# A change to a kernel

A Trainium2 kernel in Tile. Each change is traced through the code before it is run; then its result is given, and at the end why.

## The kernel

This version passes the check below. Parts that the changes do not touch are left out, as marked.

~~~python
import math
from contextlib import ExitStack
import concourse.bass as bass
import concourse.tile as tile
from concourse import mybir
from concourse.bass import ts
from concourse.masks import make_identity
from concourse._compat import with_exitstack
F32 = mybir.dt.float32
U32 = mybir.dt.uint32
U8 = mybir.dt.uint8
AF = mybir.ActivationFunctionType
ALU = mybir.AluOpType
AX = mybir.AxisListType
P = 128
# ... lines 16 to 18 left out
@with_exitstack
def kernel_body(
    ctx: ExitStack,
    tc: tile.TileContext,
    x: bass.AP,
    mem: bass.AP,
    mask: bass.AP,
    w_t: bass.AP,
    ar_t: bass.AP,
    lb: bass.AP,
    out: bass.AP,
):
    nc = tc.nc
    B, S, D = x.shape
    M = mem.shape[1]
    O = w_t.shape[1]
    ER = lb.shape[0]
    E = ar_t.shape[1] - ER
    R = ER // E
    KD = D // P
    HB = 512
    NH = O // HB
    NT = B * S // P
    TPB = S // P
    QD = D // 4
    NB = 32
    xf = x.rearrange("b s d -> (b s) d")
    of = out.rearrange("b s d -> (b s) d")
    memf = mem.rearrange("b m d -> (b m) d")
    NP = NT // 2
    NQ = NP // 2
    PPB = TPB // 2
    KH = KD // 2
    HK = KH // 2
    HH = HB // 2
    const = ctx.enter_context(tc.tile_pool(name="const", bufs=1))
    xpool = ctx.enter_context(tc.tile_pool(name="xpool", bufs=5))
    ring = ctx.enter_context(tc.tile_pool(name="ring", bufs=6))
# ... lines 57 to 63 stand in the diff
    ps_pp = ctx.enter_context(tc.tile_pool(name="ps_pp", bufs=6, space=bass.MemoryType.PSUM))
    mm, tt = nc.tensor.matmul, nc.vector.tensor_tensor
    def bank_of(name: str):
        return ps_pp.tile([P, HB], F32, tag="pp", name=name)
    def load_blocked(dst, rows):
        v = rows.rearrange("(t i) d -> i t d", i=NB)
        for q in range(4):
            nc.sync.dma_start(
                out=dst[q * NB : (q + 1) * NB], in_=v[:, :, q * QD : (q + 1) * QD]
            )
    def transpose_blocked(dst, src):
        nc.vector.transpose(
            dst.rearrange("p k (t i) -> p t k i", i=NB),
            src.rearrange("p t (k i) -> p t k i", i=NB),
        )
    xts, xss, mems = {}, {}, {}
    def load_xs(u: int):
        xss[u] = []
        for r in range(2):
            xs = ring.tile([P, 4, QD], F32, tag="ring", name=f"xs_{u}_{r}")
            load_blocked(xs, xf[(2 * u + r) * P : (2 * u + r + 1) * P, :])
            xss[u].append(xs)
    def load_xt(u: int):
        xts[u] = xpool.tile([P, 2, D], F32, tag="xt", name=f"xt_{u}")
        v = xf[2 * u * P : (2 * u + 2) * P, :].rearrange("(j p) d -> p j d", p=P)
        for r in (0, 1) if u < 2 else (slice(0, 2),):
            nc.sync.dma_start(out=xts[u][:, r, :], in_=v[:, r, :])
    def load_mem(b: int, halves=(0, 1)):
        if b not in mems:
            mems[b] = memp.tile([2 * M, D], F32, tag="mem", name=f"mem_{b}")
        for h in halves:
            nc.sync.dma_start(out=mems[b][h * M : (h + 1) * M, :], in_=mem[b])
    art_sb = const.tile([P, KD, ER + E], F32, name="art_sb")
    art_v = ar_t.rearrange("(q k i) c -> q i k c", q=4, i=NB)
    wt_v = w_t.rearrange("(q k i) o -> q i k o", q=4, i=NB)
    blk = {}
    def load_w(kh: int, oh: int):
        w = const.tile([P, KH, HB], F32, name=f"w{kh + 1}{oh + 1}")
        for q in range(4):
            nc.sync.dma_start(
                out=w[q * NB : (q + 1) * NB, :, :],
                in_=wt_v[q][:, kh * KH : (kh + 1) * KH, ts(oh, HB)],
            )
        blk[kh + 1, oh + 1] = w
    load_xt(0)
    load_mem(0, (0,))
    mask_u8 = const.tile([P, B, M], U8, name="mask_u8")
    nc.sync.dma_start(
        out=mask_u8.rearrange("p b m -> p (b m)"),
        in_=mask.rearrange("b m -> (b m)").partition_broadcast(P),
    )
    load_mem(0, (1,))
    for q in range(4):
        nc.sync.dma_start(out=art_sb[q * NB : (q + 1) * NB, :, :], in_=art_v[q])
    load_xt(1)
    load_w(0, 0)
    load_w(1, 1)
    load_w(0, 1)
    lb_sb = const.tile([ER, O], F32, name="lb_sb")
    nc.sync.dma_start(out=lb_sb, in_=lb)
    load_w(1, 0)
    load_xs(2)
    load_xt(2)
    ident = const.tile([P, P], F32, name="ident")
    make_identity(nc, ident)
    eps_sb = const.tile([P, 2], F32, name="eps_sb")
    nc.gpsimd.memset(eps_sb[:, 0:1], EPS)
    nc.gpsimd.memset(eps_sb[:, 1:2], EPS * D)
    iota_e = const.tile([P, 2, E], F32, name="iota_e")
    for e in range(E):
        nc.gpsimd.memset(iota_e[:, :, e : e + 1], float(e))
    biases, valids = {}, {}
    def mask_bias(b: int):
        biases[b] = memp.tile([P, M], F32, tag="bias", name=f"bias_{b}")
        nc.vector.tensor_copy(biases[b], mask_u8[:, b, :])
        valids[b] = memp.tile([P, 1], F32, tag="valid", name=f"valid_{b}")
        nc.vector.tensor_reduce(valids[b], biases[b], AX.X, ALU.max)
        nc.vector.tensor_scalar(biases[b], biases[b], NEG, -NEG, ALU.mult, ALU.add)
    def keep_warm(count: int, src):
        idle = bank_of("idle")
        n = src.shape[-1]
        for _ in range(count):
            mm(idle[:, :n], ident, src, start=True, stop=True)
    def row_stats(mv, src, name: str, parts: int = P):
        st = small.tile([P, D // HB, 6], F32, tag="st", name=f"st_{name}")
        for c in range(D // HB):
# ... lines 150 to 174 stand in the diff
        stds[u] = small.tile([P, 2, 1], F32, tag="std_att", name=f"std_att{u}")
        nc.scalar.activation(
# ... lines 177 to 189 stand in the diff
        nc.vector.tensor_scalar(
            mc[:M].rearrange("p (k q i) -> p k q i", q=4, i=NB) if chunks else mc[:M],
            blocked(m[:M]) if chunks else m[:M],
            mcs[b, "mv"][:M, 0:1],
            None,
            ALU.subtract,
        )
        return mc
    def void_mem(b: int):
# ... lines 199 to 205 stand in the diff
        nc.scalar.copy(mt, tr)
        mem_ts[b, chunks] = mt
    def send_mem(b: int):
        mc = centre_mem(b, False)
        mcs[b] = dram.tile([M, D], F32, tag="md", name=f"md_{b}", bufs=2)
        nc.sync.dma_start(out=mcs[b], in_=mc[:M])
        void_mem(b)
        msr = ring.tile([P, D], F32, tag="ring", name=f"ms_{b}")
        ms = msr[:, : M // NB * QD].rearrange("p (t c) -> p t c", c=QD)
# ... lines 215 to 221 stand in the diff
    def transpose_pe(parts, src, name: str):
        for c in range(2):
            v = bank_of(f"tr_{name}_{c}").rearrange("p (k i) -> p k i", i=P)
            for k in range(KH):
                nc.tensor.transpose(v[:, k, :], src[:, ts(c * KH + k, P)], ident)
            nc.scalar.copy(parts[c], v)
    def xT_tile(u: int, r: int):
        t = ring.tile([P, KD, P], F32, tag="ring", name=f"xT_{u}_{r}")
        x_ts.setdefault(u, []).append(t)
        return t
    def att_turn_pe(u: int, r: int):
        t = xT_tile(u, r)
        transpose_pe((t[:, :KH, :], t[:, KH:, :]), xts[u][:, r, :], f"x{u}_{r}")
    def att_turn(u: int):
        for r in range(2):
            transpose_blocked(xT_tile(u, r), xss[u][r])
    def att_scores(u: int):
        mt = mem_ts[u // PPB, u > 1]
        sct = ps_at.tile([2 * M, P], F32, tag="at", name=f"sct_{u}")
        for k in range(KD):
            for r in range(2):
                mm(
# ... lines 244 to 250 stand in the diff
        nc.vector.reciprocal(sts[u], stds.pop(u))
    def att_sc(u: int):
        sc = ps_at.tile([P, 2, M], F32, tag="at", name=f"sc_{u}")
        nc.tensor.transpose(sc.rearrange("p j m -> p (j m)"), scs.pop(u), ident)
        scs[u] = sc
    def att_exp(u: int):
        b, rstd, sc = u // PPB, sts.pop(u), scs.pop(u)
        s = small.tile([P, 2, M], F32, tag="s", name=f"s_{u}")
        for r in range(2):
            nc.vector.scalar_tensor_tensor(
                s[:, r, :], sc[:, r, :], rstd[:, r, :], biases[b], ALU.mult, ALU.add
            )
        mx = small.tile([P, 2], F32, tag="mx", name=f"mx_{u}")
        nc.vector.tensor_reduce(mx, s, AX.X, ALU.max, negate=True)
        den = small.tile([P, 2], F32, tag="den", name=f"den_{u}")
        for r in range(2):
            nc.scalar.activation(
                s[:, r, :], s[:, r, :], AF.Exp, bias=mx[:, r : r + 1],
                accum_out=den[:, r : r + 1],
            )
        ps[u] = s, den
    def att_divide(u: int):
        s, den = ps[u]
        rden = small.tile([P, 2], F32, tag="rden", name=f"rden_{u}")
        nc.vector.reciprocal(rden, den)
        tt(s, s, rden.unsqueeze(2).to_broadcast([P, 2, M]), ALU.mult)
        ps[u] = s
# ... lines 278 to 284 stand in the diff
        for c in range(NH):
            for r in range(2):
                ro = bank_of(f"ro_{u}_{c}_{r}")
                rows = slice(r * M, (r + 1) * M)
                mm(ro, pts[u][rows, :], m[rows, ts(c, HB)], start=True, stop=True)
                ros[u, c, r] = ro
    def att_add_tile(u: int, r: int):
        for c in range(NH):
            add(u, ros.pop((u, c, r)), r, c)
    def att_add(u: int):
        for r in range(2):
            att_add_tile(u, r)
    nst = {}
    def norm_stats(u: int, r: int, at_once: bool = True):
        mv = small.tile([P, 2], F32, tag=f"mv_ffn{r}", name=f"mv_ffn{u}_{r}")
        row_stats(mv, xts[u][:, r, :], f"ffn{u}_{r}")
        nst[u, r] = mv
        if at_once:
            norm_std(u, r)
    def norm_std(u: int, r: int):
        mv = nst[u, r]
        std = small.tile([P, 1], F32, tag=f"std_ffn{r}", name=f"std_ffn{u}_{r}")
        nc.scalar.activation(std, mv[:, 1:2], AF.Sqrt, bias=eps_sb[:, 0:1])
        nst[u, r] = mv, std
    def norm_rows(u: int, r: int, here: bool):
        mv, std = nst.pop((u, r))
        rstd = small.tile([P, 1], F32, tag=f"rstd_ffn{r}", name=f"rstd_ffn{u}_{r}")
        nc.vector.reciprocal(rstd, std)
        h = ring.tile([P, D], F32, tag="ring", name=f"h_{u}_{r}")
        hss.setdefault(u, []).append(h)
        if here:
            nc.vector.tensor_scalar(
                h.rearrange("p (k q i) -> p k q i", q=4, i=NB), blocked(xts[u][:, r, :]),
                mv[:, 0:1], rstd, ALU.subtract, ALU.mult,
            )
            return
        nmr = small.tile([P, 1], F32, tag=f"nmr{r}", name=f"nmr{u}_{r}")
        nc.vector.scalar_tensor_tensor(nmr, mv[:, 0:1], -1.0, rstd, ALU.mult, ALU.mult)
        nc.scalar.activation(h, xts[u][:, r, :], AF.Identity, bias=nmr, scale=rstd)
    def norm_send(u: int):
        hds[u] = dram.tile([2 * P, D], F32, tag="hd", name=f"hd_{u}")
        hs_in, hss[u] = hss[u], []
        for r in range(2):
            nc.sync.dma_start(out=hds[u][r * P : (r + 1) * P, :], in_=hs_in[r])
        for r in range(2):
# ... lines 330 to 336 stand in the diff
    def rt_turn_pe(u: int, r: int):
        if r == 0:
            h_tiles(u)
        transpose_pe((has[u][:, r], hbs[u][:, r]), hss[u][r], f"h{u}_{r}")
    def rt_turn_tile(u: int, r: int):
        if r == 0:
            h_tiles(u)
        half = KH * NB
        for t, c in ((has[u], 0), (hbs[u], half)):
            transpose_blocked(t[:, r], hss[u][r][:, :, c : c + half])
    def rt_turn(u: int):
# ... lines 348 to 360 stand in the diff
        idx = small.tile([P, 2, 8], U32, tag="idx", name=f"idx_{u}")
        for r in range(2):
            nc.vector.max(top[:, r, :], axl[:, r, ER : ER + E])
        dl = small.tile([P, 2, 1], F32, tag="dl", name=f"dl_{u}")
        tt(dl, top[:, :, 1:2], top[:, :, 0:1], ALU.subtract)
        e2 = small.tile([P, 2, 1], F32, tag="e2", name=f"e2_{u}")
        nc.scalar.activation(e2, dl, AF.Exp)
        for r in range(2):
            nc.vector.max_index(idx[:, r, :], top[:, r, :], axl[:, r, ER : ER + E])
        idf = small.tile([P, 2, 2], F32, tag="idf", name=f"idf_{u}")
        nc.vector.tensor_copy(idf, idx[:, :, 0:2])
        we = small.tile([P, 2, E], F32, tag="we", name=f"we_{u}")
        we2 = small.tile([P, 2, E], F32, tag="we2", name=f"we2_{u}")
        for t, i in ((we, 0), (we2, 1)):
            tt(t, iota_e, idf[:, :, i : i + 1].to_broadcast([P, 2, E]), ALU.is_equal)
        w1 = small.tile([P, 2, 1], F32, tag="w1", name=f"w1_{u}")
        nc.vector.tensor_scalar(w1, e2, 1.0, None, ALU.add)
        nc.vector.reciprocal(w1, w1)
        w2 = small.tile([P, 2, 1], F32, tag="w2", name=f"w2_{u}")
        tt(w2, w1, e2, ALU.mult)
        for t, w in ((we, w1), (we2, w2)):
            tt(t, t, w.to_broadcast([P, 2, E]), ALU.mult)
        tt(we, we, we2, ALU.add)
        for r in range(2):
            ax_e = axl[:, r, :ER].rearrange("p (e r) -> p e r", r=R)
            tt(ax_e, ax_e, we[:, r, :].unsqueeze(2).to_broadcast([P, E, R]), ALU.mult)
    def rt_turn_low_rank(u: int):
        axl = axls.pop(u)
# ... lines 389 to 395 stand in the diff
        def one():
            tt(s1, a21, a22, ALU.add)
            tt(s2, s1, a11, ALU.subtract)
        def two():
            tt(s4, a12, s2, ALU.subtract)
# ... lines 401 to 414 stand in the diff
    def weight_sums(*todo):
        for k in range(KH):
            for o, x1, x2, op in todo:
                tt(o[:, k, :], x1[:, k, :], x2[:, k, :], op)
    quarters = {}
    def quarter(w, i: int, j: int):
        return w[:, i * HK : (i + 1) * HK, j * HH : (j + 1) * HH]
    def quarter_sums(name: str, w):
        b11, b12, b21, b22 = [quarter(w, i, j) for i in (0, 1) for j in (0, 1)]
        q2, q3, q4 = [
            const.tile([P, HK, HH], F32, name=f"{name}_{i}") for i in (2, 3, 4)
        ]
        tt(q3, b22, b12, ALU.subtract)
        tt(q2, q3, b11, ALU.add)
        tt(b12, b12, b11, ALU.subtract)
        tt(q4, b21, q2, ALU.subtract)
        quarters[name] = b11, b21, b22, b12, q2, q3, q4
    def add(u: int, bank, r: int, c: int):
        xc = xts[u][:, r, ts(c, HB)]
        tt(xc, bank, xc, ALU.add)
    def lora(u: int, bank, r: int, c0: int, n: int):
        mm(bank, axwts[u][:, r, :], lb_sb[:, c0 : c0 + n], start=False, stop=True,
# ... lines 437 to 460 stand in the diff
        b5, chain = pps[u]
        if i == 5:
            add(u, b5, 1, 1)
# ... lines 464 to 537 stand in the diff
            out=of[(2 * u + r) * P : (2 * u + r + 1) * P, cols], in_=xts[u][:, r, cols]
        )
    def start():
        keep_warm(8, ident)
        for r in range(2):
            x_stats_vector(0, r)
            att_turn_pe(0, r)
        keep_warm(5, ident)
        turn_mem_pe(0, False)
        mask_bias(0)
        x_std(0)
        void_mem(0)
        keep_warm(2, ident)
        att_rstd(0)
        att_scores(0)
        att_sc(0)
        att_exp(0)
        x_stats_vector(1, 0)
        att_turn_pe(1, 0)
        att_divide(0)
        att_turn_p(0)
        att_readout(0)
        x_stats_vector(1, 1)
        x_std(1)
        att_turn_pe(1, 1)
        att_add_tile(0, 0)
        norm_stats(0, 0)
        att_add_tile(0, 1)
        norm_rows(0, 0, True)
        norm_stats(0, 1)
        att_scores(1)
        keep_warm(2, w11[:, 0, :])
        rt_turn_pe(0, 0)
        norm_rows(0, 1, True)
        att_rstd(1)
        att_sc(1)
        att_exp(1)
        product(0, 1)
        rt_turn_pe(0, 1)
        att_divide(1)
        att_turn_p(1)
        rt_low_rank(0)
        nc.scalar.mul(lb_sb, lb_sb, SCALING)
        product_add(0, 1)
        rt_sums(0)
        att_readout(1)
        weight_sums((t3, w22, w12, ALU.subtract), (t2, t3, w11, ALU.add))
        product(0, 6)
        rt_top(0)
        product_add(0, 6)
        rt_turn_low_rank(0)
        weight_sums((t1, w12, w11, ALU.subtract))
        product(0, 7)
        att_add_tile(1, 0)
        product_add(0, 7)
        norm_stats(1, 0)
        att_add_tile(1, 1)
        norm_rows(1, 0, True)
        norm_stats(1, 1)
        product(0, 5)
        product(0, 8)
        product_add(0, 5)
# ... lines 600 to 602 left out
        product(1, 1)
        product_add(0, 8)
        rt_turn_pe(1, 1)
        x_stats(2)
        att_turn(2)
        product_add(1, 1)
        rt_low_rank(1)
        rt_sums(1)
        att_scores(2)
        load_xs(3)
        load_xt(3)
        load_mem(1)
        product(1, 6, lambda: att_sc(2))
        att_rstd(2)
        att_exp(2)
        att_turn(3)
        rt_top(1)
        product_add(1, 6)
        att_divide(2)
        product(1, 5, lambda: att_turn_p(2), 2)
        rt_turn_low_rank(1)
        weight_sums((t4, w21, t2, ALU.subtract))
        product_add(1, 5)
        product(1, 7)
        product_add(1, 7)
        att_readout(2)
        product(1, 8)
        att_add(2)
        product_add(1, 8)
    def norm(u: int):
        for r in range(2):
            norm_rows(u, r, False)
        norm_send(u)
    def first_joint():
        end = joint_plain(3, 0)
        x_stats(3)
        for r in range(2):
            norm_stats(2, r)
        norm(2)
        end()
        att_scores(3)
        end = joint_plain(3, 1, lambda: att_sc(3))
        att_rstd(3)
        att_exp(3)
        end()
        att_divide(3)
        load_xs(4)
        load_xt(4)
        end = joint_plain(2, 0, lambda: att_turn_p(3), 1)
        mask_bias(1)
        send_mem(1)
        end()
        att_readout(3)
        end = joint_plain(2, 1)
        att_add(3)
        rt_turn(2)
        end()
        for r in range(2):
            norm_stats(3, r)
# ... lines 662 to 787 stand in the diff
                store(p, 1)
        pending.append(last)
    engines = mybir.EngineType
    with tc.manual_schedule(engines={engines.PE, engines.DVE, engines.Activation, engines.SP}):
        start()
        first_joint()
        for q in range(1, NQ):
            quad(2 * q)
        pending.pop()()
_OUT_SHAPE = (8, 1024, 1024)
def kernel(**inputs):
    import numpy as _np
    import concourse.bacc as _bacc
    import concourse.tile as _tile
    from concourse import mybir as _mybir
    from concourse.bass_utils import run_bass_kernel_spmd as _run
    lora_a = _np.asarray(inputs["L0_ffn_lora_A"])
    lora_b = _np.asarray(inputs["L0_ffn_lora_B"])
    n_e, n_r, d_in = lora_a.shape
    router = _np.asarray(inputs["L0_ffn_router_w"])
    laid_out = {
        "x": _np.asarray(inputs["x"]),
        "ctx": _np.asarray(inputs["ctx_2048"]),
        "mask": _np.asarray(inputs["mask_BxS2_bk0"]),
        "w_t": _np.asarray(inputs["L0_ffn_weight"]).T,
        "ar_t": _np.concatenate([lora_a.reshape(n_e * n_r, d_in), router], axis=0).T,
        "lb": lora_b.transpose(0, 2, 1).reshape(n_e * n_r, lora_b.shape[1]),
    }
    nc = _bacc.Bacc("TRN2", target_bir_lowering=False, num_devices=1)
    arrays, args = {}, []
    for name, a in laid_out.items():
        a = _np.ascontiguousarray(a)
        arrays[f"in_{name}_dram"] = a
        args.append(
            nc.dram_tensor(
                f"in_{name}_dram", a.shape, _mybir.dt.from_np(a.dtype), kind="ExternalInput"
            ).ap()
        )
    args.append(
# ... lines 827 to 832 left out
~~~

## The check

Each version is built for the chip and then run in the instruction-level simulator with its race detector on. The run must end, and the outputs must be finite and agree with the reference within bounds. A version can fail by a data race, a semaphore race, a deadlock, NaN or inf, wrong values, a read of memory that it has not written, or a refusal by the build. The simulator fills memory that was never written with NaN and refuses most reads of bytes that still belong to an earlier tile. Tile gives a tile its slot at its first write; tiles of one tag take their slots in the order in which the code first writes them, while other ready work may be reordered; a deadlock over slots is found when the kernel is built. The race detector takes semaphore waits and drains, with what follows from them, as order. Queue order serves between TensorE's matmuls and transposes, except in the row-tile case below; on another engine it does not order a compute instruction's write after an earlier compute instruction's read, whatever the distance. It also counts as data races, when nothing orders them, two engines on one PSUM bank and 32-partition quadrant, reads included; two matmuls from different row tiles of one tiling mode into one bank and quadrant; and two Pool instructions in which different Q7 cores both read or both write the same 16 partitions, the cores being counted from each operand's start partition. A wait on an engine's compute instruction covers its earlier compute instructions. Most reads of SBUF or PSUM bytes last written under another tensor's name are refused, padding included.

## Change 1, to the kernel above

~~~diff
--- before.py
+++ after.py
@@ -57,7 +57,7 @@
     turned = ctx.enter_context(tc.tile_pool(name="turned", bufs=2))
     sums = ctx.enter_context(tc.tile_pool(name="sums", bufs=1))
     memp = ctx.enter_context(tc.tile_pool(name="memp", bufs=2))
-    small = ctx.enter_context(tc.tile_pool(name="small", bufs=2))
+    small = ctx.enter_context(tc.tile_pool(name="small", bufs=1))
     dram = ctx.enter_context(tc.tile_pool(name="dram", bufs=3, space=bass.MemoryType.DRAM))
     ps_at = ctx.enter_context(tc.tile_pool(name="ps_at", bufs=1, space=bass.MemoryType.PSUM))
     ps_rt = ctx.enter_context(tc.tile_pool(name="ps_rt", bufs=1, space=bass.MemoryType.PSUM))
@@ -150,25 +150,35 @@
             nc.vector.bn_stats(st[:parts, c, :], src[:, ts(c, HB)])
         nc.vector.bn_aggr(mv, st[:parts])
     sts, stds = {}, {}
-    def x_stats(u: int):
+    def x_sums(u: int):
         sm = small.tile([P, 2, 1], F32, tag="sm", name=f"sm_{u}")
         nm = small.tile([P, 2, 1], F32, tag="nm", name=f"nm_{u}")
+        for r in range(2):
+            nc.scalar.activation(
+                nowhere, xts[u][:, r, :], AF.Identity, accum_out=sm[:, r, :]
+            )
+        nc.scalar.mul(nm, sm, -1.0 / D)
+        stds[u] = nm
+    def x_squares(u: int):
         ss = small.tile([P, 2, 1], F32, tag="ss", name=f"ss_{u}")
         for r in range(2):
             nc.scalar.activation(
-                junk, xts[u][:, r, :], AF.Identity, accum_out=sm[:, r, :]
-            )
-        nc.scalar.mul(nm, sm, -1.0 / D)
-        for r in range(2):
-            nc.scalar.activation(
-                junk, xts[u][:, r, :], AF.Square, bias=nm[:, r, :], accum_out=ss[:, r, :]
-            )
+                nowhere, xts[u][:, r, :], AF.Square, bias=stds[u][:, r, :],
+                accum_out=ss[:, r, :],
+            )
+        stds[u] = ss
+    def x_root(u: int):
+        ss = stds[u]
         stds[u] = small.tile([P, 2, 1], F32, tag="std_att", name=f"std_att{u}")
         nc.scalar.activation(stds[u], ss, AF.Sqrt, bias=eps_sb[:, 1:2])
+    def x_stats(u: int):
+        x_sums(u)
+        x_squares(u)
+        x_root(u)
     xmv = {}
     def x_stats_vector(u: int, r: int):
         if r == 0:
-            xmv[u] = small.tile([P, 2, 2], F32, tag="mv_att", name=f"mv_att{u}")
+            xmv[u] = small.tile([P, 2, 2], F32, tag="mv_att", name=f"mv_att{u}", bufs=2)
         row_stats(xmv[u][:, r, :], xts[u][:, r, :], f"att{u}_{r}")
     def x_std(u: int):
         mv = xmv.pop(u)
@@ -177,13 +187,50 @@
             stds[u], mv[:, :, 1:2], AF.Sqrt, bias=eps_sb[:, 1:2], scale=float(D)
         )
     junk = const.tile([P, D], mybir.dt.bfloat16, name="junk")
+    nowhere = junk
+    fts = {}
+    def f_sums(u: int):
+        sm = small.tile([P, 2, 1], F32, tag="smf", name=f"smf_{u}")
+        nm = small.tile([P, 2, 1], F32, tag="nmf", name=f"nmf_{u}")
+        for r in range(2):
+            nc.scalar.activation(
+                nowhere, xts[u][:, r, :], AF.Identity, accum_out=sm[:, r, :]
+            )
+        nc.scalar.mul(nm, sm, -1.0 / D)
+        fts[u] = nm
+    def f_squares(u: int):
+        nm = fts[u]
+        ss = small.tile([P, 2, 1], F32, tag="ssf", name=f"ssf_{u}")
+        for r in range(2):
+            nc.scalar.activation(
+                nowhere, xts[u][:, r, :], AF.Square, bias=nm[:, r, :], accum_out=ss[:, r, :]
+            )
+        fts[u] = nm, ss
+    def f_std(u: int):
+        nm, ss = fts[u]
+        std = small.tile([P, 2, 1], F32, tag="stdf", name=f"stdf_{u}")
+        nc.scalar.activation(std, ss, AF.Sqrt, bias=eps_sb[:, 0:1], scale=1.0 / D)
+        fts[u] = nm, std
+    def f_rows(u: int):
+        nm, std = fts.pop(u)
+        rstd = small.tile([P, 2, 1], F32, tag="rstdf", name=f"rstdf_{u}")
+        nc.vector.reciprocal(rstd, std)
+        nmr = small.tile([P, 2, 1], F32, tag="nmrf", name=f"nmrf_{u}")
+        tt(nmr, nm, rstd, ALU.mult)
+        for r in range(2):
+            h = ring.tile([P, D], F32, tag="ring", name=f"h_{u}_{r}")
+            hss.setdefault(u, []).append(h)
+            nc.scalar.activation(
+                h, xts[u][:, r, :], AF.Identity, bias=nmr[:, r, :], scale=rstd[:, r, :]
+            )
+        norm_send(u)
     def blocked(src):
         return src.rearrange("p (q k i) -> p k q i", q=4, i=NB)
     mcs, mem_ts = {}, {}
     def centre_mem(b: int, chunks: bool):
         m = mems[b]
         if (b, "mv") not in mcs:
-            mv = small.tile([P, 2], F32, tag="mv_mem", name=f"mv_mem_{b}")
+            mv = small.tile([P, 2], F32, tag="mv_mem", name=f"mv_mem_{b}", bufs=2)
             row_stats(mv[:M], m[:M], f"mem_{b}", M)
             mcs[b, "mv"] = mv
         mc = ring.tile([P, D], F32, tag="ring", name=f"memc_{b}_{chunks}")
@@ -199,7 +246,7 @@
         nc.scalar.activation(mems[b], mems[b], AF.Identity, scale=valids[b])
     def turn_mem_pe(b: int, chunks: bool):
         mc = centre_mem(b, chunks)
-        mt = memp.tile([P, KD, M], F32, tag="memT", name=f"memT_{b}_{chunks}")
+        mt = memp.tile([P, KD, M], F32, tag="memT", name=f"memT_{b}_{chunks}", bufs=1)
         tr = ps_at.tile([P, KD, M], F32, tag="at", name=f"trm_{b}_{chunks}")
         for k in range(KD):
             nc.tensor.transpose(tr[:, k, :], mc[:M, ts(k, P)], ident[:M, :M])
@@ -215,7 +262,7 @@
         load_blocked(ms, mcs[b])
         mcs[b, "ms"] = ms
     def turn_mem(b: int):
-        mt = memp.tile([P, KD, M], F32, tag="memT", name=f"memT_{b}_True")
+        mt = memp.tile([P, KD, M], F32, tag="memT", name=f"memT_{b}_True", bufs=1)
         transpose_blocked(mt, mcs[b, "ms"])
         mem_ts[b, True] = mt
     x_ts, scs, ps, pts, ros, hds, hss = {}, {}, {}, {}, {}, {}, {}
@@ -244,7 +291,7 @@
                     sct[r * M : (r + 1) * M, :], mt[:, k, :], x_ts[u][r][:, k, :],
                     start=(k == 0), stop=(k == KD - 1),
                 )
-        scs[u] = small.tile([2 * M, P], F32, tag="tp", name=f"scts_{u}")
+        scs[u] = small.tile([2 * M, P], F32, tag="tp", name=f"scts_{u}", bufs=2)
         nc.scalar.copy(scs[u], sct)
     def att_rstd(u: int):
         sts[u] = small.tile([P, 2, 1], F32, tag="rstd_att", name=f"rstd_att{u}")
@@ -278,7 +325,7 @@
     def att_turn_p(u: int):
         ptp = ps_at.tile([2 * M, P], F32, tag="at", name=f"ptp_{u}")
         nc.tensor.transpose(ptp, ps.pop(u).rearrange("p j m -> p (j m)"), ident)
-        pts[u] = small.tile([2 * M, P], F32, tag="tp", name=f"pt_{u}")
+        pts[u] = small.tile([2 * M, P], F32, tag="tp", name=f"pt_{u}", bufs=2)
         nc.scalar.copy(pts[u], ptp)
     def att_readout(u: int):
         m = mems[u // PPB]
@@ -330,7 +377,7 @@
             hs = ring.tile([P, 4, QD], F32, tag="ring", name=f"hs_{u}_{r}")
             load_blocked(hs, hds[u][r * P : (r + 1) * P, :])
             hss[u].append(hs)
-    has, hbs, axls, axwts, sms = {}, {}, {}, {}, {}
+    has, hbs, pas, axls, axwts, sms = {}, {}, {}, {}, {}, {}
     def h_tiles(u: int):
         has[u] = turned.tile([P, 2, KH, P], F32, tag="hA", name=f"hA_{u}")
         hbs[u] = turned.tile([P, 2, KH, P], F32, tag="hB", name=f"hB_{u}", bufs=3)
@@ -348,13 +395,18 @@
         for r in range(2):
             rt_turn_tile(u, r)
     def rt_low_rank(u: int):
-        axls[u] = small.tile([P, 2, ER + E], F32, tag="axl", name=f"axl_{u}", bufs=1)
-        pa = ps_rt.tile([P, 2, ER + E], F32, tag="rt", name=f"pa_{u}")
-        for r in range(2):
-            for k in range(KD):
-                h = (has[u] if k < KH else hbs[u])[:, r, k % KH, :]
-                mm(pa[:, r, :], h, art_sb[:, k, :], start=(k == 0), stop=(k == KD - 1))
-        nc.scalar.copy(axls[u], pa)
+        for r in range(2):
+            rt_low_rank_tile(u, r)
+    def rt_low_rank_tile(u: int, r: int):
+        if r == 0:
+            pas[u] = ps_rt.tile([P, 2, ER + E], F32, tag="rt", name=f"pa_{u}")
+        pa = pas[u]
+        for k in range(KD):
+            h = (has[u] if k < KH else hbs[u])[:, r, k % KH, :]
+            mm(pa[:, r, :], h, art_sb[:, k, :], start=(k == 0), stop=(k == KD - 1))
+        if r == 1:
+            axls[u] = small.tile([P, 2, ER + E], F32, tag="axl", name=f"axl_{u}", bufs=1)
+            nc.scalar.copy(axls[u], pas.pop(u))
     def rt_top(u: int):
         axl = axls[u]
         top = small.tile([P, 2, 8], F32, tag="top", name=f"top_{u}")
@@ -389,7 +441,7 @@
         trw = ps_rt.tile([ER, 2, P], F32, tag="rt", name=f"trw_{u}")
         for r in range(2):
             nc.tensor.transpose(trw[:, r, :], axl[:, r, :ER], ident)
-        axwts[u] = small.tile([ER, 2, P], F32, tag="axwt", name=f"axwt_{u}")
+        axwts[u] = small.tile([ER, 2, P], F32, tag="axwt", name=f"axwt_{u}", bufs=2)
         nc.scalar.copy(axwts[u], trw)
     def block_sums(outs, a11, a12, a21, a22):
         s1, s2, s3, s4 = outs
@@ -401,14 +453,18 @@
             tt(s3, a11, a21, ALU.subtract)
         return one, two
     def rt_sums(u: int):
-        outs = [
-            sums.tile([P, KH, P], F32, tag=f"s{i}", name=f"s{i}_{u}", bufs=1 if i < 4 else 2)
-            for i in range(1, 5)
+        sms[u] = sums.tile([P, 2, KH, P], F32, tag="s14", name=f"s14_{u}", bufs=2)
+        s2, s3 = [
+            sums.tile([P, 2, HK, P], F32, tag=f"s{i}", name=f"s{i}_{u}").rearrange(
+                "p h k i -> p (h k) i"
+            )
+            for i in (2, 3)
         ]
+        outs = sss[u] = sms[u][:, 0], s2, s3, sms[u][:, 1]
         ha, hb = has[u], hbs[u]
         for do in block_sums(outs, ha[:, 0], hb[:, 0], ha[:, 1], hb[:, 1]):
             do()
-        sms[u] = outs
+    sss = {}
     w11, w21, w22, w12 = blk[1, 1], blk[2, 1], blk[2, 2], blk[1, 2]
     t2, t3, t4 = [const.tile([P, KH, HB], F32, name=f"t{i}") for i in (2, 3, 4)]
     t1 = w12
@@ -437,24 +493,26 @@
            skip_group_check=True)
     def block(bank, a, w, start: bool, between=None, after: int = 0):
         n = a.shape[1]
+        if between and not isinstance(between, dict):
+            between = {after: between}
         for k in range(n):
             mm(bank, a[:, k, :], w[:, k, :], start=(start and k == 0), stop=(k == n - 1),
                skip_group_check=True)
-            if k == after and between:
-                between()
+            if between and k in between:
+                between[k]()
     pps = {}
     def product(u: int, i: int, between=None, after: int = 0):
         if i == 1:
-            pps[u] = bank_of(f"b5_{u}"), bank_of(f"ch_{u}")
+            pps[u] = bank_of(f"b5_{u}") if u < 2 else None, bank_of(f"ch_{u}")
         b5, chain = pps[u]
         if i == 1:
             block(chain, has[u][:, 0], w11, True, between, after)
         elif i == 5:
-            block(b5, sms[u][0], t1, True, between, after)
+            block(b5, sms[u][:, 0], t1, True, between, after)
         elif i == 6:
-            block(chain, sms[u][1], t2, False, between, after)
+            block(chain, sss[u][1], t2, False, between, after)
         elif i == 7:
-            block(chain, sms[u][2], t3, False, between, after)
+            block(chain, sss[u][2], t3, False, between, after)
         else:
             lora(u, chain, 1, HB, HB)
     def product_add(u: int, i: int):
@@ -464,74 +522,82 @@
             add(u, b5, 0, 1)
         else:
             add(u, chain, *{1: (0, 0), 6: (0, 1), 7: (1, 0), 8: (1, 1)}[i])
-    L2 = {2: (0, 0), 3: (0, 1), 4: (1, 0)}
+    L2 = {2: (0, 0), 3: (0, 1), 4: (1, 0), 5: (None, 1)}
     def joint_plain(i: int, p: int, between=None, after: int = 0):
         r, c = L2[i]
         bank = bank_of(f"j{i}_{p}")
         a, w = {
-            2: (hbs[p][:, 0], w21), 3: (sms[p][3], w22), 4: (hbs[p][:, 1], t4)
+            2: (hbs[p][:, 0], w21), 3: (sms[p][:, 1], w22), 4: (hbs[p][:, 1], t4)
         }[i]
         block(bank, a, w, True, between, after)
         lora(p, bank, r, c * HB, HB)
         return lambda: add(p, bank, r, c)
     jss = {}
     def joint_sums(i: int, u: int):
-        both = i != 3
+        tags = "s2", "s3", "q3", "q4"
         outs = [
-            sums.tile([P, 2, HK, P], F32, tag=f"q{j}", name=f"q{j}_{i}_{u}")
-            for j in range(1, 5)
+            sums.tile([P, 2, HK, P], F32, tag=t, name=f"{t}_j{i}_{u}") for t in tags
         ]
-        if both:
-            up, lo = hbs[u], hbs[u + 1]
-            do = block_sums(
-                outs, up[:, :, :HK], up[:, :, HK:], lo[:, :, :HK], lo[:, :, HK:]
-            )
-            for r, j in ((0, 2), (1, 4)):
-                jss[j] = [o[:, r] for o in outs]
-        else:
-            up, lo = sms[u][3], sms[u + 1][3]
-            outs = [o[:, 0] for o in outs]
-            do = block_sums(outs, up[:, :HK], up[:, HK:], lo[:, :HK], lo[:, HK:])
-            jss[3] = outs
-        return do
-    def joint(i: int, u: int, early=(), fill=()):
+        of_pair = sms if i == 5 else hbs
+        up, lo = of_pair[u], of_pair[u + 1]
+        for r, j in ((0, 5), (1, 3)) if i == 5 else ((0, 2), (1, 4)):
+            jss[j] = [o[:, r] for o in outs]
+        return block_sums(
+            outs, up[:, :, :HK], up[:, :, HK:], lo[:, :, :HK], lo[:, :, HK:]
+        )
+    def joint(i: int, u: int, hooks):
         v = u + 1
         r, c = L2[i]
-        up = {
-            2: lambda p: hbs[p][:, 0], 3: lambda p: sms[p][3], 4: lambda p: hbs[p][:, 1]
-        }[i]
-        a, d = up(u), up(v)
+        a, d = [
+            {2: hbs[p][:, 0], 3: sms[p][:, 1], 4: hbs[p][:, 1], 5: sms[p][:, 0]}[i]
+            for p in (u, v)
+        ]
         s1, s2, s3, s4 = jss.pop(i)
-        b11, b21, b22, q1, q2, q3, q4 = quarters[{2: "w21", 3: "w22", 4: "t4"}[i]]
+        name = {2: "w21", 3: "w22", 4: "t4", 5: "t1"}[i]
+        b11, b21, b22, q1, q2, q3, q4 = quarters[name]
         lower, upper = bank_of(f"jl{i}_{u}"), bank_of(f"ju{i}_{u}")
         p2, p5, p4, chain = [b[:, k * HH : (k + 1) * HH] for b in (upper, lower) for k in (0, 1)]
+        def to_x(p, src, first: int, n: int):
+            cols = slice(c * HB + first, c * HB + first + n)
+            if r is None:
+                xc = xts[p][:, :, cols]
+                src = src.unsqueeze(1).to_broadcast([P, 2, n])
+            else:
+                xc = xts[p][:, r, cols]
+            tt(xc, src, xc, ALU.add)
         def part(p, k: int, src):
-            xc = xts[p][:, r, c * HB + k * HH : c * HB + (k + 1) * HH]
-            tt(xc, src, xc, ALU.add)
+            to_x(p, src, k * HH, HH)
+        def low(p, bank, k: int):
+            if r is not None:
+                lora(p, bank, r, c * HB + k * HH, HH)
+        def hook(step: int):
+            for do in hooks.get(step, ()):
+                do()
         block(p4, d[:, HK:], q4, True)
-        lora(v, p4, r, c * HB, HH)
-        for do in early[:1]:
-            do()
+        low(v, p4, 0)
+        hook(1)
         block(chain, a[:, :HK], b11, True)
         part(u, 0, chain)
-        for do in early[1:]:
-            do()
+        hook(2)
         block(p2, a[:, HK:], b21, True)
-        lora(u, p2, r, c * HB, HH)
+        low(u, p2, 0)
+        hook(3)
         block(p5, s1, q1, True)
         part(v, 1, p5)
+        hook(4)
         block(chain, s2, q2, False)
         part(u, 1, chain)
-        for do in fill:
-            do()
+        hook(5)
         block(p5, s4, b22, False)
-        lora(u, p5, r, c * HB + HH, HH)
+        low(u, p5, 1)
+        hook(6)
         block(chain, s3, q3, False)
         part(v, 0, chain)
-        add(u, upper, r, c)
+        to_x(u, upper, 0, HB)
+        hook(7)
         def end():
-            lora(v, chain, r, c * HB + HH, HH)
-            add(v, lower, r, c)
+            low(v, chain, 1)
+            to_x(v, lower, 0, HB)
         return end
     def store(u: int, r: int, cols=slice(0, D)):
         nc.sync.dma_start(
@@ -662,126 +728,149 @@
         norm(3)
         store(0, 0)
         store(1, 0)
-        rt_low_rank(2)
         x_stats(4)
         quarter_sums("w22", w22)
         end = joint_plain(4, 0)
+        turn_mem(1)
+        att_turn(4)
+        load_xs(5)
+        end()
+        att_scores(4)
         rt_sums(2)
-        turn_mem(1)
-        end()
-        end = joint_plain(4, 1)
-        att_turn(4)
-        quarter_sums("w21", w21)
+        end = joint_plain(4, 1, lambda: att_sc(4), 1)
+        att_rstd(4)
+        att_exp(4)
+        quarter_sums("t1", t1)
+        att_divide(4)
         def last():
             end()
             for p in (0, 1):
                 store(p, 1)
+            att_turn_p(4)
         pending.append(last)
     pending = []
     def quad(u: int):
-        v, n, m = u + 1, u + 2, u + 3
+        v, n, m, f = [u + i for i in range(1, 5)]
         more = n < NP
-        far = n + 2 < NP
-        b = n // PPB + 1
-        new_mem = (n + 2) % PPB == 0 and b < B
+        far = f < NP
+        b = f // PPB
+        new_mem = far and f % PPB == 0
         product(u, 1)
         pending.pop()()
+        product_add(u, 1)
         if more:
             load_xt(m)
         if new_mem:
             load_mem(b)
-        product_add(u, 1)
-        if more:
-            att_scores(n)
-        product(u, 6, (lambda: att_sc(n)) if more else None)
-        if more:
-            att_rstd(n)
-            att_exp(n)
+        rt_low_rank_tile(u, 0)
         rt_turn(v)
-        if more:
-            load_xs(m)
+        product(u, 6)
+        if more:
+            att_turn(m)
         product_add(u, 6)
-        if more:
-            att_divide(n)
-        product(u, 5, (lambda: att_turn_p(n)) if more else None, 2)
+        if far:
+            load_xs(f)
+            load_xt(f)
+        rt_low_rank_tile(u, 1)
+        product(u, 7)
         rt_top(u)
-        product_add(u, 5)
-        product(u, 7, lambda: rt_turn_low_rank(u), 1)
+        if more:
+            x_sums(m)
+            x_squares(m)
         product_add(u, 7)
-        rt_low_rank(v)
+        if more:
+            att_readout(n)
+            att_scores(m)
+            rt_turn_low_rank(u)
+            att_add(n)
         rt_sums(v)
-        if u == 2:
-            quarter_sums("t4", t4)
-        if more:
-            x_stats(m)
-        product(u, 8)
-        product_add(u, 8)
-        if more:
-            att_readout(n)
-            att_turn(m)
-        product(v, 1)
-        if more:
-            att_add(n)
-            norm_stats(n, 0, False)
-        product_add(v, 1)
-        if more:
-            norm_stats(n, 1, False)
-            att_scores(m)
-            for r in range(2):
-                norm_std(n, r)
-        product(v, 6, (lambda: att_sc(m)) if more else None)
-        if more:
-            att_rstd(m)
-            att_exp(m)
-            norm(n)
-            if far:
-                load_xs(n + 2)
-                load_xt(n + 2)
-        product_add(v, 6)
-        if more:
-            att_divide(m)
-        rt_top(v)
-        product(v, 5, (lambda: att_turn_p(m)) if more else None, 2)
-        product_add(v, 5)
-        product(v, 7, lambda: rt_turn_low_rank(v), 1)
-        for do in joint_sums(3, u):
-            do()
-        product_add(v, 7)
         if new_mem:
             mask_bias(b)
             send_mem(b)
+        if u == 2:
+            quarter_sums("w21", w21)
+        if more:
+            product(v, 1, {1: lambda: product(u, 8), 2: lambda: att_sc(m)})
+            product_add(u, 8)
+            product_add(v, 1)
+            rt_low_rank_tile(v, 0)
+            x_root(m)
+            att_rstd(m)
+            f_sums(n)
+            att_exp(m)
+            att_divide(m)
+            product(v, 6, lambda: att_turn_p(m), 2)
+            f_squares(n)
+            f_std(n)
+        else:
+            product(v, 1, {0: lambda: rt_turn_low_rank(u), 2: lambda: product(u, 8)})
+            product_add(u, 8)
+            product_add(v, 1)
+            rt_low_rank_tile(v, 0)
+            product(v, 6)
+        if far:
+            att_turn(f)
+        product_add(v, 6)
+        rt_low_rank_tile(v, 1)
+        product(v, 7)
+        rt_top(v)
+        if more:
+            f_rows(n)
+        if new_mem:
+            turn_mem(b)
+        product_add(v, 7)
+        one, two = joint_sums(5, u)
+        one()
         if more:
             att_readout(m)
-        product(v, 8)
-        product_add(v, 8)
-        if more:
+        if far:
+            x_sums(f)
+            att_scores(f)
+        if u == 2:
+            quarter_sums("t4", t4)
+        if more:
+            rt_turn_low_rank(v)
             att_add(m)
-        turns = [lambda r=r: rt_turn_tile(n, r) for r in range(2)] if more else []
-        end = joint(3, u, (), turns[:1])
+        two()
+        def low_v():
+            product(v, 8)
+            product_add(v, 8)
+        if more:
+            hooks = {1: [low_v]}
+        else:
+            hooks = {1: [lambda: rt_turn_low_rank(v)], 3: [low_v]}
+        if far:
+            x_squares(f)
+            x_root(f)
+            hooks[3] = [lambda: att_sc(f)]
+            hooks[5] = [lambda: att_rstd(f), lambda: att_exp(f)]
+        end_5 = joint(5, u, hooks)
+        hooks = {1: [end_5]}
+        if more:
+            f_sums(m)
+            f_squares(m)
+            f_std(m)
+            hooks[5] = [lambda: rt_turn(n)]
+        if far:
+            hooks[1].append(lambda: att_divide(f))
+            hooks[3] = [lambda: att_turn_p(f)]
+        end_3 = joint(3, u, hooks)
         one, two = joint_sums(2, u)
         one()
-        stats = [lambda r=r: norm_stats(m, r) for r in range(2)] if more else []
-        end = joint(2, u, (end, two), turns[1:] + stats)
-        if more:
-            norm(m)
-            rt_low_rank(n)
-            end()
+        hooks = {1: [end_3], 2: [two]}
+        if more:
+            hooks[5] = [lambda: f_rows(m)]
+        end_2 = joint(2, u, hooks)
+        def rows_0():
+            end_2()
             for p in (u, v):
                 store(p, 0)
-            rt_sums(n)
-        if new_mem:
-            turn_mem(b)
-        if far:
-            x_stats(n + 2)
-            end_4 = joint(4, u, (), [lambda: att_turn(n + 2)])
-        elif more:
-            end_4 = joint(4, u)
-        else:
-            def end_2():
-                end()
-                for p in (u, v):
-                    store(p, 0)
-            end_4 = joint(4, u, [end_2])
+            if m + 2 < NP:
+                load_xs(m + 2)
+        hooks = {1: [rows_0]}
+        if more:
+            hooks[5] = [lambda: rt_sums(n)]
+        end_4 = joint(4, u, hooks)
         def last():
             end_4()
             for p in (u, v):
~~~

### Trace

1. Hunks in order.
- `small` goes from bufs=2 to bufs=1. `mv_att`, `mv_mem`, `tp` and `axwt` are pinned at 2, `memT` at 1.
- `x_stats` splits into `x_sums`, `x_squares`, `x_root`; `nowhere = junk`.
- New ScalarE norm `f_sums` to `f_rows`, tags `smf`, `nmf`, `ssf`, `stdf`, `rstdf`, `nmrf`, `ring`.
- `rt_low_rank` splits per tile (`rt`, `axl`).
- `rt_sums`: s1 and s4 share `s14` (bufs 2); `s2`, `s3` have one slot each.
- `block` takes a dict of hooks; `b5` exists only for u<2.
- `joint_sums` reuses `s2`, `s3`, `q3`, `q4`; new `joint(5)` on `t1`.
- `first_joint` and `quad` are reordered.

2. Sizes. B=8, S=D=1024: NT=64, NP=32, NQ=16, PPB=4, KD=8, KH=4, HK=2, HH=256. Quads run u=2,4,…,30, and `new_mem` holds when f=u+4 is a multiple of 4. The schedule is manual on PE, DVE, ACT and SP, so a slot's first writer that precedes the previous tile's reader on one engine would be a cycle.

3. Does `small` at one slot hold two live tiles in a tag? In `start`, `st` is consumed by `bn_aggr` at once, and `s_0` dies at `att_turn_p(0)` before `att_exp(1)`. `mv_ffn0` of pair 0 dies at `norm_rows(0, 0, True)` before `norm_stats(1, 0)`. Lines 600 to 602 are left out. In the quad, `nm_m` dies in `x_squares(m)` and `ss_m` in `x_root(m)`, both before the f versions. `std_att` of f dies at `att_rstd(f)` in hook 5. `s_m` dies at `att_turn_p(m)` before `att_exp(f)`. `f_rows(n)` ends `nmf`, `stdf` before `f_sums(m)`. Each tag alternates cleanly.

4. Does `tp` fit two slots? For u=2 the order is pt_4, scts_5, pt_5, scts_6, pt_6, scts_7. pt_4 is read by `att_readout(4)` before scts_5; pt_5 by `att_readout(m)` before scts_6; pt_6 by the next quad's `att_readout(n)`. `at` (one bank) runs sct, sc, ptp per pair without overlap.

5. `memT` at one slot. The second call `turn_mem_pe(0, True)` is not in the printed lines; `att_scores(2)` needs it, and the last reader of the False tile, `att_scores(1)`, is early in `start`. `turn_mem(1)` follows `att_scores(3)`. At u=4, `turn_mem(2)` follows `att_scores(7)` and precedes `att_scores(8)`. One slot serves.

6. `axwt`, `rt`, `axl`. axwt_2 takes axwt_0's slot; its last reader is `end()` of `joint_plain(4, 0)`. axwt_3 takes axwt_1's, last read in `joint_plain(4, 1)`. Later, axwt_v's last reader is `end_4`, popped before `rt_turn_low_rank(u+2)`. `rt` runs pa_u, trw_u, pa_v, trw_v. In the last quad trw_30 is hook 0 of `product(31, 1)`, before pa_31, and trw_31 follows `rt_top(31)`.

7. `s2`/`s3`: s2_u is read by `product(u, 6)`, s3_u by `product(u, 7)`, then `rt_sums(v)`; v's readers precede `joint_sums(5, u)`. With `outs = s2, s3, q3, q4`, `one()` writes the first two. The j5 tiles are read through `joint(3)`, whose `block(chain, s3, q3)` and `block(p5, s4, b22)` come before `joint_sums(2)`. `rt_sums(n)` at hook 5 of `joint(4)` rewrites tags `s2`, `s3`; their j2 readers, `block(p5, s1, q1)` and `block(chain, s2, q2)`, are already issued. `s14_n` needs a free `s14` slot; `s14_u` is last read as `a` in `joint(3)`. No cycle here.

8. `xt`, five slots, u=2: xt_0 to xt_4 are live. `last()` stores 0 and 1, then `load_xt(5)` and `load_xt(6)` follow on SP. At u=4, 2 and 3 are stored before 7 and 8 load.

9. `ring`, six slots, u=2. Entering: xs_5 (2), hs_3 (2). `rt_turn(3)` and `att_turn(5)` free all four; xs_6 takes 2. `att_turn(6)` frees them; `f_rows(4)` takes h_4 and hs_4, 4 in all. `rt_turn(4)` frees hs_4; `f_rows(5)` takes 4, h_5 freed by its send; xs_7 takes 2. At u=4, `send_mem` adds memc and ms beside xs_8: 4. Then ms, h_6, hs_6: 5. In `first_joint`, `att_turn(4)` precedes `load_xs(5)`: hs_3, ms_1, xs_4 make 5. The peak stays within 6.

10. `pp`, six banks. Entering u=2: j4_1, ch_2. At `att_readout(n)`: ch_u plus four ro banks, 5; `att_add(n)` waits on those matmuls. At `att_readout(m)`: ch_v plus four, 5. `joint(5)`: ch_v, jl5, ju5. `joint(3)`: jl5, jl3, ju3. Later quads enter with jl4 and ch_u.

11. `mem`, `bias`, `valid`, two slots. mem_2 loads at u=4 into mem_0's slot, last read by `att_readout(3)`. mem_1 is read by pairs 6 and 7 in that quad, and mem_3 loads only at u=8. bias_2 is written while bias_1 still serves `att_exp(7)`: two live tiles, two slots.

12. Written-bits in `joint`. upper = p2|p5, lower = p4|chain. The Trainium skill, PSUM — Partial Sum Buffer, states that a starting matmul clears the bits of the whole bank, not the data. `chain` starts after p4 and its `low` are complete; `p5` starts after p2 and its `low`. Hooks write only other banks. With `r is None`, `low` emits nothing. The nested `product(u, 8)` writes ch_u while ch_v accumulates, a different bank.

13. Values of `joint(5)`. P5 = s1·t1 belongs to column half 1 of both tiles, as `add(u, b5, 1, 1)` and `add(u, b5, 0, 1)` did. `L2[5] = (None, 1)` adds it to `xts[p][:, :, cols]` with a broadcast PSUM input, the only PSUM operand. `jss[5]` takes index 0 (s1), `jss[3]` index 1 (s4), matching `sms[u][:, 0]` and `[:, 1]`. The unchanged tail of `two()` lies partly between hunks. Stores follow all four joints' contributions: row 0 after `end_2`, row 1 after `end_4`; `low_v` and `end_5` come earlier.

14. Do in-place quarter sums clobber a live weight? `quarter_sums` overwrites quarter b12. `t1` is last read whole by `product(1, 5)`; `t4`, itself derived from `w21`, was formed in `start`. `w21` is last read by `joint_plain(2, 1)`, `t4` by `joint_plain(4, 1)`. `product(u, 1/6/7)` read `w11`, `t2`, `t3`, untouched.

15. New norm. std = sqrt(ss/D + EPS), h = x·rstd + (−mean·rstd). `f_sums(n)` follows `att_add(n)` and `f_rows(n)` precedes any `product(n, 1)`; `f_rows(m)` precedes `rt_turn(v)` of the next quad. `junk` is only written, a tracked tile outside any critical section.

16. Space, bytes per partition. New t1 quarters: 3×2048 = +6144. `sums` before: s1–s3 6144, s4 4096, q1–q4 8192 = 18432; after: `s14` 8192, four tags 8192 = 16384, −2048. `memT` drops one slot; `s` (2·M·4) and small tags halve. The net growth is below 4096 bytes. ER and E are not printed, so the total cannot be formed.

17. Weighing. No slot cycle, stale read or wrong sum was found. The riskiest new access is `rt_sums(n)` rewriting `s2`/`s3` inside `joint(4)`, closed by `hook(5)` standing after `block(chain, s2, q2, False)`. Residual risks are an SBUF refusal, then a deadlock from unseen lines. The forecast is a pass.

Verdict before the run: it passes the check (chance of passing: 72 in 100).

### Result

The version passed the check.

## Why change 1 passed

A near version deadlocked:

~~~text
DeadlockException: Deadlock detected!
Tile xT_4_0_993 (needed by I-994, InstStreamTranspose from kernel.py::75) is waiting for a slot of tag 'ring' of pool 'ring' (bufs=6); all of that tag's slots are held by hs_3_0_946, hs_3_1_951, xs_4_0_849, xs_4_1_854, xs_5_0_958, xs_5_1_963.
If the tiles on a line above must be live at the same time, raise bufs= for their tag or give some of them another tag.
  line 918, in kernel: with _tile.TileContext(nc) as tc:
~~~

From that version to this one:

~~~diff
--- before.py
+++ after.py
@@ -504,5 +504,5 @@
     def product(u: int, i: int, between=None, after: int = 0):
         if i == 1:
-            pps[u] = bank_of(f"b5_{u}"), bank_of(f"ch_{u}")
+            pps[u] = bank_of(f"b5_{u}") if u < 2 else None, bank_of(f"ch_{u}")
         b5, chain = pps[u]
         if i == 1:
@@ -729,5 +729,4 @@
         store(0, 0)
         store(1, 0)
-        load_xs(5)
         x_stats(4)
         quarter_sums("w22", w22)
@@ -735,4 +734,5 @@
         turn_mem(1)
         att_turn(4)
+        load_xs(5)
         end()
         att_scores(4)
~~~

The place that decides is the six-slot `ring` tag at `att_turn(4)` in `first_joint`. The deciding rule comes from the message and the check: a tile gets its slot at its first write, and, if all of that tag's slots are held, waits until a holder of its tag is released. `att_turn(4)` transposes xs_4_0 into xT_4_0 and xs_4_1 into xT_4_1, and both the sources and the results are `ring` tiles.

In the near version `load_xs(5)` stood before `x_stats(4)`. The message lists six holders: hs_3_0, hs_3_1, xs_4_0, xs_4_1, xs_5_0, xs_5_1. xs_4_0 is freed only by the transpose that is waiting for xT_4_0. xs_4_1 and xs_5 are read by later VectorE transposes, and hs_3 by `rt_turn(v)` in the first quad, all behind it in the manual VectorE order.

The passing version places `load_xs(5)` after `att_turn(4)`. `turn_mem(1)` has freed ms_1, so hs_3 and xs_4 hold 4 slots. xT_4_0 makes 5 and releases xs_4_0, and xT_4_1 makes 5 and releases xs_4_1. xs_5 then brings the count to 6, and `att_scores(4)` on TensorE frees both xT_4 tiles without needing a ring slot. In `quad`, `load_xs(f)` likewise follows `att_turn(m)`. The pass comes from the build and the simulator; on the chip it is not run.

The trace in hindsight. Step 9 decided it by noting "`att_turn(4)` precedes `load_xs(5)`", but its counts omit the xT tiles, which are `ring` tiles. "`rt_turn(3)` and `att_turn(5)` free all four" is true of the entering tiles but leaves out xT_5, which takes two slots until `att_scores(5)`, so xs_6 makes 4. "4 in all" leaves out xT_6, live until `att_scores(6)`; counting h_4 and hs_4 together with it makes 6. "ms, h_6, hs_6: 5" also omits xT_8's two; that stage fits only because each h is freed by its send before the hs loads need the slot. Step 13's "`end_5` come earlier" holds. Step 6 misnames axwt_0's last reader: it is the `lora` matmul inside `joint_plain(4, 0)`, while `end()` only adds the bank into x; the order it needs still holds. Step 2 omits `far`: at u=28, f=32 is a multiple of 4, yet `new_mem` is false. Steps 3 and 5 rested on left-out lines, and step 16 on an M that is not printed. The pass settles the SBUF space and slot-deadlock doubts.

To carry over. When a load is moved among tiles of a shared tag under a manual schedule, count every tile of that tag, transpose outputs included, at each first write. Check that a free slot exists where an instruction reads one tile of the tag and writes another.
